# A change to a kernel

A Trainium2 kernel in Tile. Each change is traced through the code before it is run; then its result is given, and at the end why.

## The inputs

From the reference program:

~~~python
kernel_name = 'mk_recurrent_d2_jaxref_r8_3048f7'
~~~

The reference program's inputs, by name, type and shape:

~~~text
L0_attn_x: float32 [16, 512, 128]
L0_attn_w_in: float32 [256, 128]
L0_attn_b_in: float32 [256]
L0_attn_w_a: float32 [128, 1, 32]
L0_attn_b_a: float32 [128]
L0_attn_w_b: float32 [128, 1, 32]
L0_attn_b_b: float32 [128]
L0_attn_w_out: float32 [128, 256]
L0_attn_b_out: float32 [128]
L0_ffn_wqkv: float32 [2, 128, 1536]
L0_ffn_q_scale: float32 [2, 64]
L0_ffn_k_scale: float32 [2, 64]
L0_ffn_wo: float32 [2, 512, 128]
L0_ffn_ln_g: float32 [2, 128]
L0_ffn_ln_b: float32 [2, 128]
L0_ffn_w1: float32 [2, 128, 682]
L0_ffn_b1: float32 [2, 682]
L0_ffn_w2: float32 [2, 341, 128]
L0_ffn_b2: float32 [2, 128]
L1_attn_Wq: float32 [128, 128]
L1_attn_bq: float32 [128]
L1_attn_Wk: float32 [128, 128]
L1_attn_bk: float32 [128]
L1_attn_Wv: float32 [128, 128]
L1_attn_bv: float32 [128]
L1_attn_Wo: float32 [128, 128]
L1_attn_bo: float32 [128]
L1_ffn_gamma_x: float32 [128]
L1_ffn_gamma_slot: float32 [128]
L1_ffn_slot_embeds: float32 [8, 64, 128]
L1_ffn_w1: float32 [128, 512]
L1_ffn_w2: float32 [512, 128]
~~~

## The kernel

This version passes the check below. Parts that the changes do not touch are left out, as marked.

~~~python
from contextlib import ExitStack
import numpy as np
import concourse.bass as bass
import concourse.tile as tile
from concourse import mybir
from concourse.masks import make_identity
F32 = mybir.dt.float32
F32R = mybir.dt.float32r
BF = mybir.dt.bfloat16
AF = mybir.ActivationFunctionType
ALU = mybir.AluOpType
AX = mybir.AxisListType
PSUM = bass.MemoryType.PSUM
DRAM = bass.MemoryType.DRAM
T = 512
D = 128
NW = 6
WS = 96
HID = 341
CH = [(0, 128), (128, 128), (256, 85)]
BIG = 1.0e30
ISQ8 = 1.0 / float(np.sqrt(8.0))
SQ128 = float(np.sqrt(128.0))
NBUF = {
    "s0": 2, "q0": 4, "B0": 2, "hT0": 2, "wq0": 2, "rt0": 2, "kT0": 2, "qT0": 2, "y0": 3, "pt0": 2, "xi0": 3,
    "sa": 4, "qka": 2, "QSc": 3, "KSc": 3, "mmc": 1,
    "sd": 5, "ond": 1,
    "sb": 2, "Db": 1, "Cb": 1, "xrb": 2, "xTb": 1, "slb": 1, "prb": 1,
}
NPSUM = {"pq": 1, "sc": 1, "x": 1, "y": 1, "a": 1, "s1": 1, "s2": 1, "pv": 1}
TAGS = {"pq0": "pq", "pq1": "pq", "sc0": "sc", "sc1": "sc", "tr0": "x", "tr1": "y", "aA": "a", "aS1": "a", "aS2": "a", "aM": "a", "s1": "s1", "s2": "s2", "pv": "pv"}
TAIL = {
    ("aA", 2): ["tr0"], ("aA", 1): ["tr0"], ("aM", 2): ["tr1"], ("aM", 1): ["tr1"],
    ("s1", 1): ["s1", "pq0"], ("s2", 1): ["s2", "sc0"], ("s2", 2): ["s2", "sc0"],
}
TLS = True
CONV = 1.8
TOT = {"C": 204.0, "L0": 96.0, "A": 24.0, "S1": 57.0, "S2": 52.6, "M": 33.0}
PLAN = [("L0", 0.0, 0.98), ("L0b", 1.4, 0.98), ("A", 2.6, 0.5), ("S1", 3.282, 0.98), ("S2", 3.782, 0.98), ("M", 3.4, 0.95)]
def tables():
    f = np.float32
    half = np.arange(0, 64, 2, dtype=f)
    inv = f(1.0) / f(10000.0) ** (half / f(64))
    t = np.arange(T, dtype=f)
    fr = t[:, None] * inv[None, :]
    base = (half + f(0.4 * 64)) / f(1.4 * 64)
    power = (t - f(T // 2)) / f(32.0)
    sc = base[None, :] ** power[:, None]
    cos, sin = np.cos(fr), np.sin(fr)
    rot = np.stack(
        [
            np.concatenate([cos * sc, cos * sc], 1),
            np.concatenate([-sin * sc, sin * sc], 1),
            np.concatenate([cos / sc, cos / sc], 1),
            np.concatenate([-sin / sc, sin / sc], 1),
        ]
    ).astype(f)
    theta = f(10000.0) ** (-np.arange(0, 8, 2, dtype=f) / f(8))
    fr = t[:, None] * theta[None, :]
    rm = np.concatenate([np.cos(fr), np.sin(fr)], 1).astype(f)
    c, s = rm[:, ::2], rm[:, 1::2]
    rope = np.stack(
        [
            np.concatenate([c, s], 1),
            np.concatenate([-s, c], 1),
            np.concatenate([-c, -s], 1),
            np.concatenate([s, -c], 1),
        ]
    ).astype(f)
    tau = np.arange(64)[:, None]
    kap = np.arange(128)[None, :]
    ok = (kap >= tau) & (kap <= tau + 64)
    m = np.where(ok, 0.0, -BIG).astype(f)
    m0 = np.where(ok & (kap >= 64), 0.0, -BIG).astype(f)
    mask = np.zeros((128, 4, 128), f)
    for p in range(4):
        mask[:64, p] = m0 if p == 0 else m
        mask[64:, p] = m
    return rot, rope, mask.reshape(128, 512)
def bc_row(ap, parts):
    return ap.rearrange("(o d) -> o d", o=1).to_broadcast([parts, ap.shape[0]])
def body(ctx, tc, a):
    nc = tc.nc
    NB = a["x"].shape[0]
    V, S, G, PE = nc.vector, nc.scalar, nc.gpsimd, nc.tensor
    dma = nc.sync.dma_start
    bcp = NW * NB
    const = ctx.enter_context(tc.tile_pool(name="const", bufs=1))
    dram = ctx.enter_context(tc.tile_pool(name="dram", bufs=1, space=DRAM))
    psb = ctx.enter_context(tc.tile_pool(name="psB", bufs=1, space=PSUM))
    def pst(par, nm):
        g = TAGS[("s1", "s2", "aA", "pv")[par]]
        return psb.tile([128, 512], F32, tag=g, name=nm, bufs=NPSUM[g])
    s0d = dram.tile([NB, T, D], F32, name="s0d")
    xnd = dram.tile([NB, 128, 512], F32, name="xnd")
    xnTd = dram.tile([NB, 128, 512], F32, name="xnTd")
    part = dram.tile([WS // 4, bcp, 512], F32, name="part")
    ident = const.tile([128, 128], F32, name="ident")
    make_identity(nc, ident)
    identb = const.tile([128, 128], BF, name="identb")
    V.tensor_copy(identb, ident)
    mhalf = const.tile([128, 16], F32, name="mhalf")
    G.memset(mhalf, -0.5)
    def layer_stats(pool, src, par, nm):
        st = pool.tile([128, 4, 6], F32, tag=f"st{par}", name=f"st{nm}")
        mv = pool.tile([128, 4, 2], F32, tag=f"mv{par}", name=f"mv{nm}")
        for p in range(4):
            V.bn_stats(st[:, p, :], src[:, p, :])
            V.bn_aggr(mv[:, p, :], st[:, p, :])
        ve = pool.tile([128, 4], F32, tag=f"ve{par}", name=f"ve{nm}")
        V.tensor_scalar(ve, mv[:, :, 1], 1e-5, None, ALU.add)
        rs = pool.tile([128, 4], F32, tag=f"rs{par}", name=f"rs{nm}")
        G.tensor_tensor(rs, ve, mhalf[:, 0:4], ALU.pow)
        return mv, rs
    def normalise(dst, src, mv, rs):
        for p in range(4):
            V.tensor_scalar(dst[:, p, :], src[:, p, :], mv[:, p, 0:1], rs[:, p : p + 1], ALU.subtract, ALU.mult)
    def transpose4(dst, src, par, nm, eng):
        pt = pst(par, nm)
        for p in range(4):
            PE.transpose(pt[:, p * 128 : p * 128 + 128], src(p), ident)
        eng(dst, pt)
    wo = const.tile([128, 2, 4, 128], F32, name="wo")
    w1h = const.tile([128, 2, 2 * HID], F32R, name="w1h")
    w1l = const.tile([128, 2, 2 * HID], F32R, name="w1l")
    w2 = const.tile([128, 2, 3, 128], F32, name="w2")
    b1 = const.tile([128, 2, 2, 3], F32, name="b1")
    rot = const.tile([128, 2, 2, 4, 2, 64], F32, name="rot")
    maskb = const.tile([128, 512], BF, name="maskb")
    wqd = dram.tile([2, 4, 128, 2, 384], F32R, name="wqd")
    with ExitStack() as st:
        sp = st.enter_context(tc.tile_pool(name="setup", bufs=1))
        for l in range(2):
            wq = sp.tile([128, 1536], F32, name="wq", tag="wq")
            dma(out=wq, in_=a["wqkv"][l])
            wqh = sp.tile([128, 1536], F32R, name="wqh", tag="wqh")
            V.tensor_copy(wqh, wq)
            wql = sp.tile([128, 1536], F32R, name="wql", tag="wql")
            V.tensor_tensor(wql, wq, wqh.bitcast(F32), ALU.subtract)
            for k, t in enumerate((wqh, wql)):
                dma(out=wqd[l].rearrange("c p k n -> k p c n")[k].bitcast(F32), in_=t.bitcast(F32).rearrange("p (c n) -> p c n", c=4))
            dma(out=wo[:, l], in_=a["wo"][l].rearrange("(c p) d -> p c d", p=128))
            w1 = sp.tile([128, 2 * HID], F32, name="w1", tag="w1")
            dma(out=w1, in_=a["w1"][l])
            for j, (r, n) in enumerate(CH):
                dma(out=w2[:n, l, j, :], in_=a["w2"][l, r : r + n, :])
                for k in range(2):
                    dma(out=b1[:n, l, k, j : j + 1], in_=a["b1"][l, k * HID + r : k * HID + r + n].rearrange("(p o) -> p o", o=1))
            dma(out=w2[85:86, l, 2, :], in_=a["b2"][l : l + 1, :])
            lgb = sp.tile([128, 2], F32, name=f"lgb{l}")
            dma(out=lgb[:, 0:1], in_=a["ln_g"][l].rearrange("(p o) -> p o", o=1))
            dma(out=lgb[:, 1:2], in_=a["ln_b"][l].rearrange("(p o) -> p o", o=1))
            for k in range(2):
                for j, (r, n) in enumerate(CH):
                    pb = pst(j % 2, f"pb{l}{k}{j}")
                    PE.matmul(pb[:n, 0:1], w1[:, k * HID + r : k * HID + r + n], lgb[:, 1:2], start=True, stop=True)
                    V.tensor_tensor(b1[:n, l, k, j : j + 1], b1[:n, l, k, j : j + 1], pb[:n, 0:1], ALU.add)
            V.tensor_scalar(w1, w1, lgb[:, 0:1], None, ALU.mult)
            V.tensor_copy(w1h[:, l, :], w1)
            V.tensor_tensor(w1l[:, l, :], w1, w1h[:, l, :].bitcast(F32), ALU.subtract)
            qkb = sp.tile([128, 2, 64], F32, name=f"qkb{l}")
# ... lines 162 to 164 left out
            qks = sp.tile([128, 2, 64], F32, name=f"qks{l}")
            V.tensor_copy(qks[:, :, 0:32], qkb[:, :, 32:64])
            V.tensor_copy(qks[:, :, 32:64], qkb[:, :, 0:32])
            for i in range(4):
                rt = sp.tile([128, 4, 64], F32, name=f"rt{l}{i}", tag="rt", bufs=2)
                dma(out=rt, in_=a["rot"][i].rearrange("(n p) d -> p n d", p=128))
                sc = (qks if i % 2 else qkb)[:, i // 2, :]
                V.tensor_tensor(rot[:, l, i % 2, :, i // 2, :], rt, sc[:, None, :].to_broadcast([128, 4, 64]), ALU.mult)
        mf = sp.tile([128, 512], F32, name="mf")
        dma(out=mf, in_=a["mask"])
        V.tensor_copy(maskb, mf)
    wk0 = ctx.enter_context(tc.tile_pool(name="wk0", bufs=2))
    hbuf, vbuf = [], []
    for l in range(2):
        t = wk0.tile([128, 4, 128], F32, name=f"hbuf{l}", bufs=1)
# ... lines 180 to 182 left out
        for i in range(2):
            v = wk0.tile([128, 4, 128], F32, name=f"vbuf{l}{i}", bufs=1)
            vs = wk0.tile([128, 4, 128], F32, name=f"vsbuf{l}{i}", bufs=1)
# ... lines 186 to 189 left out
    mxd = dram.tile([2, 4, 2, 2048], F32R, name="mxd")
    scq = dram.tile([2, 512, 512], F32R, name="scq")
    sck = dram.tile([2, 512, 2, 512], F32R, name="sck")
    x1d = dram.tile([4, T, D], F32, name="x1d")
    pools = {"0": wk0}
    cnt = [0, 0]
    def mk(sid, b, dflt):
        def tl(shape, tag, dt=F32):
            cnt[0] += 1
            tg = f"{tag}{sid}"
            return pools[sid].tile(shape, dt, tag=tg, name=f"{tag}{sid}_{b}_{cnt[0]}", bufs=NBUF.get(tg, 2))
        def pt_(nm, tag=dflt):
            cnt[0] += 1
            alt = TAIL.get((tag, NB - b))
            if alt:
                tag = alt[cnt[1] % len(alt)]
                cnt[1] += 1
            return psb.tile([128, 512], F32, tag=TAGS[tag], name=f"{nm}{sid}_{b}_{cnt[0]}", bufs=NPSUM[TAGS[tag]])
        def quad(src, nm, tag=dflt):
            pt = pt_(nm, tag)
            for p in range(4):
                PE.transpose(pt[:, p * 128 : p * 128 + 128], src(p), ident)
            return pt
        def split(pt, tag):
            t = tl([128, 2, 512], tag, F32R)
            S.copy(t[:, 0, :], pt)
            V.tensor_tensor(t[:, 1, :], pt, t[:, 0, :].bitcast(F32), ALU.subtract)
            return t
        return tl, pt_, quad, split
    def mm3(out, lh, ll, rh, rl, start=True, stop=True):
        PE.matmul(out, lh, rh, start=start, stop=False)
        PE.matmul(out, lh, rl, start=False, stop=False)
        PE.matmul(out, ll, rh, start=False, stop=stop)
    def load_x(tl, b, tag):
        x = tl([128, 4, 128], tag)
        dma(out=x, in_=a["x"][b].rearrange("(n p) d -> p n d", p=128))
        return x
    def layer(b, l, box):
        tl, pt_, quad, split = mk("0", b, f"tr{l}")
        if l == 0:
            xf = tl([128, 4, 128], "xi")
            dma(out=xf, in_=xnd[b].rearrange("t (p d) -> t p d", p=4))
            box[b] = xf
        xf = box[b]
        def shift(src):
            h = hbuf[l]
            dma(out=h[:, :, 0:64], in_=src[:, :, 0:64])
            dma(out=h[1:128, :, 64:128], in_=src[0:127, :, 64:128])
            dma(out=h[0:1, 1:4, 64:128], in_=src[127:128, 0:3, 64:128])
            return h
        h = shift(xf)
        yield 4
        hT = split(quad(lambda p: h[:, p, :], "hT"), "hT")
        oT = tl([128, 4, 512], "B")
        yield 2
        def proj(c):
            wq = tl([128, 2, 384], "wq", F32R)
            G.dma_start(out=wq, in_=wqd[l, c])
            ss = tl([128, 4, 4], "ss")
            rt = tl([128, 4, 4, 64], "rt")
            v, vs = vbuf[l][c % 2]
            for p in range(4):
                pq = pt_("pq", f"pq{l}")
                cs = slice(p * 128, p * 128 + 128)
                mm3(pq[:, 0:384], hT[:, 0, cs], hT[:, 1, cs], wq[:, 0, :], wq[:, 1, :])
                q3 = pq[:, 0:256].rearrange("t (g d) -> t g d", g=4)
                sq = tl([128, 4, 64], "q")
                S.activation(sq, q3, AF.Square)
                S.copy(v[:, p, :], pq[:, 256:384])
                t1 = tl([128, 2, 2, 64], "q")
                V.tensor_tensor(
                    t1, pq[:, 0:256].rearrange("t (i h d) -> t i h d", i=2, h=2),
                    rot[:, l, 0, p, :, None, :].to_broadcast([128, 2, 2, 64]), ALU.mult,
                )
                t2 = tl([128, 2, 2, 2, 32], "q")
                V.tensor_tensor(
                    t2, pq[:, 0:256].rearrange("t (i h s d) -> t i h s d", i=2, h=2, s=2)[:, :, :, ::-1, :],
                    rot[:, l, 1, p].rearrange("t i (s d) -> t i s d", s=2)[:, :, None, :, :].to_broadcast([128, 2, 2, 2, 32]), ALU.mult,
                )
                V.tensor_reduce(ss[:, p, :], sq, AX.X, ALU.add)
                G.tensor_tensor(
                    rt[:, p].rearrange("t g d -> t (g d)"), t1.rearrange("t i h d -> t (i h d)"),
                    t2.rearrange("t i h s d -> t (i h s d)"), ALU.add,
                )
                yield 1.3
            dma(out=vs[0:64, 1:4], in_=v[64:128, 0:3])
            dma(out=vs[64:128], in_=v[0:64])
            ssf = ss.rearrange("t p g -> t (p g)")
            V.tensor_scalar(ssf, ssf, 1e-24, None, ALU.max)
            y = tl([128, 4, 4], "y")
            G.tensor_tensor(y.rearrange("t p g -> t (p g)"), ssf, mhalf, ALU.pow)
            G.tensor_tensor(rt[:, :, 2:4], rt[:, :, 2:4], y[:, :, 2:4, None].to_broadcast([128, 4, 2, 64]), ALU.mult)
            yield 0.5
            pj[c] = (rt, y, v, vs)
        def turn(c):
            rt, y, v, vs = pj.pop(c)
            qT = tl([128, 512], "qT")
            S.copy(qT, quad(lambda p: rt[:, p, 0:2, :].rearrange("t g d -> t (g d)"), "qT"))
            yield 1
            kT = tl([128, 512], "kT")
            S.copy(kT, quad(lambda p: rt[:, p, 2:4, :].rearrange("t g d -> t (g d)"), "kT"))
            yield 1
            pj[c] = (qT, kT, y, v, vs)
        def attend(c):
            qT, kT, y, v, vs = pj.pop(c)
            prTs = []
            for hh in range(2):
                r0 = 64 * hh
                sc = pt_("sc", f"sc{l}")
                s4 = sc.rearrange("t (p k) -> t p k", p=4)
                for u in range(8):
                    q0 = 64 * (u % 2)
                    k0 = 64 * max(u - 1, 0)
                    PE.matmul(
                        s4[q0 : q0 + 64, u // 2, :],
                        qT[r0 : r0 + 64, 64 * u : 64 * u + 64],
                        kT[r0 : r0 + 64, k0 : k0 + 128] if u else kT[r0 : r0 + 64, None, 0:64].to_broadcast([64, 2, 64]),
                        start=(u < 2), stop=False,
                    )
                PE.matmul(sc, identb, maskb, start=False, stop=True)
                yield 1.2
                m = tl([128, 4], "m")
                V.tensor_reduce(m, s4, AX.X, ALU.max, negate=True)
                V.tensor_tensor(m, m, y[:, :, hh], ALU.mult)
                pr = tl([128, 4, 128], "s")
                sm = tl([128, 4], "sm")
                for p in range(4):
                    S.activation(pr[:, p, :], s4[:, p, :], AF.Exp, bias=m[:, p : p + 1], scale=y[:, p, hh : hh + 1], accum_out=sm[:, p : p + 1])
                V.reciprocal(sm, sm)
                G.tensor_tensor(pr, pr, sm[:, :, None].to_broadcast([128, 4, 128]), ALU.mult)
                yield 1.5
                prT = tl([128, 512], "pt")
                S.copy(prT, quad(lambda p: pr[:, p, :], "prT"))
                prTs.append(prT)
                yield 1
            po = pt_("po")
            for u in range(8):
                for hh in range(2):
                    PE.matmul(
                        po[64 * hh : 64 * hh + 64, 64 * u : 64 * u + 64],
                        (v if u % 2 else vs)[:, u // 2, 64 * hh : 64 * hh + 64],
                        prTs[hh][:, 64 * u : 64 * u + 64],
                        start=True, stop=True,
                    )
            S.copy(oT[:, c, :], po)
            yield 2
        pj = {}
        yield from proj(0)
        for c in range(4):
# ... lines 339 to 341 left out
            yield from attend(c)
        pw = pt_("pw")
        for p in range(4):
            for c in range(4):
                PE.matmul(pw[:, p * 128 : p * 128 + 128], oT[:, c, p * 128 : p * 128 + 128], wo[:, l, c, :], start=(c == 0), stop=(c == 3))
        V.tensor_tensor(xf, xf, pw.rearrange("t (p d) -> t p d", p=4), ALU.add)
        yield 4
        h = shift(xf)
        yield 3
        mv, rs = layer_stats(wk0, h, "_0", f"C{b}{l}")
        hn = tl([128, 4, 128], "s")
        normalise(hn, h, mv, rs)
        yield 3
        hnT = split(quad(lambda p: hn[:, p, :], "hnT"), "hT")
        hh = tl([128, 3, 512], "B")
        G.memset(hh[64:128, 2, :], 1.0)
        yield 2
        for j, (r, n) in enumerate(CH):
            pg = pt_("pg")
            cs = slice(HID + r, HID + r + n)
            mm3(pg[:n], w1h[:, l, cs], w1l[:, l, cs], hnT[:, 0, :], hnT[:, 1, :])
            S.activation(hh[:n, j, :], pg[:n], AF.Identity, bias=b1[:n, l, 1, j : j + 1])
            yield 0.8
        S.activation(hh[:, 0:2, :], hh[:, 0:2, :], AF.Gelu)
        S.activation(hh[:85, 2, :], hh[:85, 2, :], AF.Gelu)
        for j, (r, n) in enumerate(CH):
            pa = pt_("pa")
            cs = slice(r, r + n)
            mm3(pa[:n], w1h[:, l, cs], w1l[:, l, cs], hnT[:, 0, :], hnT[:, 1, :])
            V.scalar_tensor_tensor(hh[:n, j, :], pa[:n], b1[:n, l, 0, j : j + 1], hh[:n, j, :], ALU.add, ALU.mult)
            yield 0.8
        pw = pt_("pw2")
        for p in range(4):
            for j, (r, n) in enumerate(CH):
                n1 = 86 if j == 2 else n
                PE.matmul(pw[:, p * 128 : p * 128 + 128], hh[:n1, j, p * 128 : p * 128 + 128], w2[:n1, l, j, :], start=(j == 0), stop=(j == 2))
        V.tensor_tensor(xf, xf, pw.rearrange("t (p d) -> t p d", p=4), ALU.add)
        yield 3
    def pre(b):
        g0 = box.pop(b)
        tl, pt_, quad, split = mk("a", b, "aA")
        x = load_x(tl, b, "s")
        s0 = tl([128, 4, 128], "s")
        dma(out=s0, in_=s0d[b].rearrange("(n p) d -> p n d", p=128))
        th = tl([128, 4, 128], "s")
        S.activation(th, g0, AF.Tanh, scale=0.5)
        V.scalar_tensor_tensor(th, th, 1.0, g0, ALU.add, ALU.mult)
        G.tensor_tensor(th, th, s0, ALU.mult)
        x1 = tl([128, 4, 128], "s")
        V.scalar_tensor_tensor(x1, th, 0.5, x, ALU.mult, ALU.add)
        dma(out=x1d[b % 4].rearrange("(n p) d -> p n d", p=128), in_=x1)
        yield 3
        mv, rs = layer_stats(pools["a"], x1, "_a", f"D{b}")
        xn1 = tl([128, 4, 128], "s")
        normalise(xn1, x1, mv, rs)
        nn = tl([128, 4], "nn")
        V.tensor_tensor(nn, mv[:, :, 1], rs, ALU.mult)
        V.tensor_tensor(nn, nn, rs, ALU.mult)
        V.tensor_scalar(nn, nn, 128.0, 1e-24, ALU.mult, ALU.max)
        rr = tl([128, 4], "rr")
        G.tensor_tensor(rr, nn, mhalf[:, 0:4], ALU.pow)
# ... lines 403 to 409 left out
        xnT = tl([128, 512], "s")
        S.copy(xnT, quad(lambda p: xn1[:, p, :], "xnT"))
        yield 1
        qk = [tl([128, 4, 128], "qk") for _ in range(2)]
        Vt = Vts[b % 2]
        for p in range(4):
            py = pt_("py")
            PE.matmul(py[:, :384], xnT[:, p * 128 : p * 128 + 128], wl1, start=True, stop=True)
            yb = tl([128, 48, 4, 2], "s")
            V.tensor_tensor(yb.rearrange("t h i e -> t (h i e)"), py[:, :384], bl1, ALU.add)
            t1 = tl([128, 48, 2, 4], "s")
            t2 = tl([128, 48, 2, 4], "s")
            for k_, t in ((0, t1), (1, t2)):
                G.tensor_tensor(
                    t, yb[:, :, None, :, k_].to_broadcast([128, 48, 2, 4]),
                    rope[:, k_, p].rearrange("t (a i) -> t a i", a=2)[:, None, :, :].to_broadcast([128, 48, 2, 4]), ALU.mult,
                )
            t1f = t1.rearrange("t h a i -> t (h a i)")
            t2f = t2.rearrange("t h a i -> t (h a i)")
            for i in range(2):
                G.tensor_tensor(qk[i][:, p, :], t1f[:, 128 * i : 128 * i + 128], t2f[:, 128 * i : 128 * i + 128], ALU.add)
            G.tensor_tensor(
                Vt[:, p, 0:144].rearrange("t (h r) -> t h r", r=9)[:, :, 0:8], t1f[:, 256:384].rearrange("t (h i) -> t h i", i=8),
                t2f[:, 256:384].rearrange("t (h i) -> t h i", i=8), ALU.add,
            )
            yield 2
# ... lines 436 to 450 left out
    def first(b):
        tl, pt_, quad, split = mk("c", b, "aS1")
        for G_ in range(4):
            QS = tl([128, 512], "QS", F32R)
            KS = tl([128, 2, 512], "KS", F32R)
# ... lines 456 to 459 left out
            for qt in range(4):
                for g in range(4):
                    sc = pt_("s1", "s1")
                    r0 = 64 * (g // 2)
                    PE.matmul(sc, QS[r0 : r0 + 64, qt * 128 : qt * 128 + 128], KS[r0 : r0 + 64, g % 2, :], start=True, stop=True)
                    V.tensor_reduce(mx[:, g, qt : qt + 1], sc, AX.X, ALU.max)
                    yield 0.7
            pm = pt_("pm")
            PE.transpose(pm[:16, 0:128], mx.rearrange("t g q -> t (g q)"), ident)
            mm = tl([16, 2, 128], "mm", F32R)
            S.activation(mm[:, 0, :], pm[:16, 0:128], AF.Copy, scale=-1.0)
            V.scalar_tensor_tensor(mm[:, 1, :], pm[:16, 0:128], -1.0, mm[:, 0, :].bitcast(F32), ALU.mult, ALU.subtract)
            dst = mxd[b % 2, G_]
# ... lines 473 to 477 left out
    def second(b):
        tl, pt_, quad, split = mk("d", b, "aS2")
        on = tl([128, 4, 2, 4, 2, 8], "on")
        Vt = Vts[b % 2]
        for G_ in range(4):
            QS, KS = qks.pop((b, G_))
            pv = pt_("pv", "pv")
            for kt in range(4):
                es = []
                for g in range(4):
                    sc = pt_("s2", "s2")
                    r0 = 64 * (g // 2)
                    PE.matmul(sc, KS[r0 : r0 + 64, g % 2, kt * 128 : kt * 128 + 128], QS[r0 : r0 + 64, :], start=True, stop=True)
                    e = tl([128, 512], "s")
                    S.activation(e, sc, AF.Exp, scale=ISQ8)
                    es.append(e)
                    yield 0.6
                for g in range(4):
                    hd = 8 * (g % 2) + 2 * G_ + g // 2
                    q = 2 * (g % 2) + g // 2
                    PE.matmul(
                        pv[32 * q : 32 * q + 32, :], Vt[:, kt, 9 * hd : 9 * hd + 32], es[g],
                        start=(kt == 0), stop=(kt == 3),
                    )
            ou = tl([128, 512], "s")
            S.copy(ou, pv)
            yield 0.5
            pu4 = quad(lambda p: ou[:, p * 128 : p * 128 + 128], "pu").rearrange("t (p g r) -> t p g r", p=4, g=4)
            ri = tl([128, 4, 4], "ri1")
            V.reciprocal(ri, pu4[:, :, :, 8])
            V.tensor_tensor(
                on[:, :, :, G_].rearrange("t p s h r -> t p s (h r)"), pu4[:, :, :, 0:8],
                ri[:, :, :, None].to_broadcast([128, 4, 4, 8]), ALU.mult,
            )
            yield 0.8
        x1 = tl([128, 4, 128], "s")
        dma(out=x1, in_=x1d[b % 4].rearrange("(n p) d -> p n d", p=128))
        o5 = on.rearrange("t p s a h (i e) -> t p (s a h) i e", e=2)
        t1 = tl([128, 4, 16, 2, 4], "s")
        t2 = tl([128, 4, 16, 2, 4], "s")
        for k_, t in ((0, t1), (1, t2)):
            for hf in range(2):
                G.tensor_tensor(
                    t[:, :, :, hf, :], o5[:, :, :, :, k_],
                    rope[:, 2 + k_, :, None, 4 * hf : 4 * hf + 4].to_broadcast([128, 4, 16, 4]), ALU.mult,
                )
        ao = tl([128, 4, 128], "s")
        G.tensor_tensor(ao.rearrange("t p c -> t (p c)"), t1.rearrange("t p h a i -> t (p h a i)"), t2.rearrange("t p h a i -> t (p h a i)"), ALU.add)
        yield 3
        aoT = tl([128, 512], "s")
        S.copy(aoT, quad(lambda p: ao[:, p, :], "aoT"))
        pw = pt_("pwo")
        for p in range(4):
            PE.matmul(pw[:, p * 128 : p * 128 + 128], aoT[:, p * 128 : p * 128 + 128], wol1, start=True, stop=True)
        s1 = tl([128, 4, 128], "s")
        V.tensor_tensor(s1, pw.rearrange("t (p d) -> t p d", p=4), bol1[:, None, :].to_broadcast([128, 4, 128]), ALU.add)
        yield 2
        Cx, prx = prs.pop(b)
        for s2 in range(2):
            pu = pt_("puo")
            for i in range(2):
                p = 2 * s2 + i
                for st_ in range(4):
                    PE.matmul(pu[:, i * 129 : i * 129 + 129], Cx[:, st_, p * 128 : p * 128 + 128], prx[:, st_, :], start=(st_ == 0), stop=(st_ == 3))
            u3 = pu[:, 0:258].rearrange("s (i d) -> s i d", i=2)
            rc = tl([128, 2], "rc")
            V.reciprocal(rc, u3[:, :, 128])
            V.tensor_scalar(rc, rc, 0.5, None, ALU.mult)
            th = tl([128, 2, 128], "s")
            for i in range(2):
                S.activation(th[:, i, :], u3[:, i, 0:128], AF.Tanh, scale=rc[:, i : i + 1])
            V.scalar_tensor_tensor(th, th, 1.0, u3[:, :, 0:128], ALU.add, ALU.mult)
            G.tensor_tensor(th, th, s1[:, 2 * s2 : 2 * s2 + 2, :], ALU.mult)
            for i in range(2):
                V.scalar_tensor_tensor(x1[:, 2 * s2 + i, :], th[:, i, :], rc[:, i : i + 1], x1[:, 2 * s2 + i, :], ALU.mult, ALU.add)
            yield 2
        dma(out=a["out"][b].rearrange("(n p) d -> p n d", p=128), in_=x1)
        yield 0
    def moe(b, xrs, prs):
        xr = xrs.pop(b)
        tl, pt_, quad, split = mk("b", b, "aM")
        xrT = split(quad(lambda p: xr[:, p, 0:128], "xrT"), "xT")
        yield 1
        Dx = tl([128, 4, 512], "D")
        for k_ in range(4):
            pl = pt_("plT")
            cs = slice(k_ * 128, k_ * 128 + 128)
            mm3(pl, seh[:, cs], sel[:, cs], xrT[:, 0, :], xrT[:, 1, :])
            m = tl([128, 1], "m")
            V.tensor_reduce(m, pl, AX.X, ALU.max, negate=True)
            e = tl([128, 512], "s")
            S.activation(e, pl, AF.Exp, bias=m)
            pe = pt_("plTT")
            for p in range(4):
                PE.transpose(pe[:, p * 128 : p * 128 + 128], e[:, p * 128 : p * 128 + 128], ident)
            S.copy(Dx[:, :, cs], pe.rearrange("t (p s) -> t p s", p=4))
            yield 2
        sl = tl([128, 4, 128], "sl")
        for s2 in range(2):
            psl = pt_("psl")
            for i in range(2):
                st_ = 2 * s2 + i
                for p in range(4):
                    PE.matmul(psl[:, i * 129 : i * 129 + 129], Dx[:, p, st_ * 128 : st_ * 128 + 128], xr[:, p, :], start=(p == 0), stop=(p == 3))
            rc = tl([128, 2], "rc")
            V.reciprocal(rc, psl[:, 0:258].rearrange("s (i d) -> s i d", i=2)[:, :, 128])
            for i in range(2):
                S.activation(sl[:, 2 * s2 + i, :], psl[:, i * 129 : i * 129 + 128], AF.Copy, scale=rc[:, i : i + 1])
            yield 2
        slT = tl([128, 512], "s")
        S.copy(slT, quad(lambda p: sl[:, p, :], "slT"))
        yield 1
        hf_ = tl([128, 4, 512], "D")
        for j in range(4):
            ph = pt_("ph")
            PE.matmul(ph, wf1[:, j * 128 : j * 128 + 128], slT, start=True, stop=True)
            S.copy(hf_[:, j, :], ph)
            yield 1
        S.activation(hf_, hf_, AF.Gelu)
        yield 1
        prx = tl([128, 4, 129], "pr")
        G.memset(prx[:, :, 128:129], 1.0)
        pp = pt_("pp")
        for st_ in range(4):
            for j in range(4):
                PE.matmul(pp[:, st_ * 128 : st_ * 128 + 128], hf_[:, j, st_ * 128 : st_ * 128 + 128], wf2[:, j, :], start=(j == 0), stop=(j == 3))
        S.copy(prx[:, :, 0:128], pp.rearrange("s (a d) -> s a d", a=4))
        Cx = tl([128, 4, 512], "C")
        for p in range(4):
            pl = pt_("pl")
            cs = slice(p * 128, p * 128 + 128)
            mm3(pl, xrT[:, 0, cs], xrT[:, 1, cs], seh, sel)
            m = tl([128, 1], "m")
            V.tensor_reduce(m, pl, AX.X, ALU.max, negate=True)
            e = tl([128, 512], "s")
            S.activation(e, pl, AF.Exp, bias=m)
            pe = pt_("plT")
            for k_ in range(4):
                PE.transpose(pe[:, k_ * 128 : k_ * 128 + 128], e[:, k_ * 128 : k_ * 128 + 128], ident)
            S.copy(Cx[:, :, cs], pe.rearrange("s (k t) -> s k t", k=4))
            yield 2
        prs[b] = (Cx, prx)
        yield 4
    def conv():
        with ExitStack() as st:
            big = st.enter_context(tc.tile_pool(name="big", bufs=1))
            wk = st.enter_context(tc.tile_pool(name="wk", bufs=2))
            winT = big.tile([128, 256], F32, name="winT")
            dma(out=winT, in_=a["w_inT"])
            binb = big.tile([128, 2, 128], F32, name="binb")
            for k in range(2):
                dma(out=binb[:, :, 64 * k : 64 * k + 64], in_=bc_row(a["b_in"], 128).rearrange("p (k c j) -> p k c j", k=2, c=2)[:, k])
            bab = big.tile([bcp, 2, 128], F32, name="bab")
            dma(out=bab[:, 0, :], in_=bc_row(a["b_a"], bcp))
            dma(out=bab[:, 1, :], in_=bc_row(a["b_b"], bcp))
            woutT = big.tile([128, 2, 128], F32, name="woutT")
# ... lines 634 to 636 left out
            boutb = big.tile([bcp, 128], F32, name="boutb")
            dma(out=boutb, in_=bc_row(a["b_out"], bcp))
            Z = big.tile([128, 128, WS], F32, name="Z")
            xnTs = []
            for i in range(2):
                t = big.tile([128, 32 + T + 64], F32, name=f"xnTp{i}")
                V.memset(t, 0.0)
                xnTs.append(t)
            for ck in range(2):
                wc = winT.rearrange("p (k c j) -> p c k j", k=2, c=2)[:, ck]
                for b in range(NB):
                    xnT = xnTs[b % 2]
                    if ck == 0:
                        xt = wk.tile([128, 4, 128], F32, tag="xA", name=f"xA{b}")
# ... lines 651 to 653 left out
                        dma(out=xnd[b], in_=xt.rearrange("t p d -> t (p d)"))
                        pt = pst(2 + b % 2, f"ptA{b}")
                        for p in range(4):
                            PE.transpose(pt[:, p * 128 : p * 128 + 128], xt[:, p, :], ident)
                        S.copy(xnT[:, 32 : 32 + T], pt)
                        dma(out=xnTd[b], in_=xnT[:, 32 : 32 + T])
                    else:
                        dma(out=xnT[:, 32 : 32 + T], in_=xnTd[b])
                    for w2 in range(2):
                        pz = pst(w2, f"pz{ck}_{b}_{w2}")
                        for i in range(3):
                            w = 3 * w2 + i
                            PE.matmul(pz[:, i * 128 : i * 128 + 128], xnT[:, WS * w : WS * w + 128], wc, start=True, stop=True)
                        V.tensor_tensor(
                            Z[:, :, :bcp].rearrange("r c (w b) -> r w c b", b=NB)[:, 3 * w2 : 3 * w2 + 3, :, b],
                            pz[:, 0:384].rearrange("r (w c) -> r w c", w=3),
                            binb[:, ck][:, None, :].to_broadcast([128, 3, 128]),
                            ALU.add,
                        )
                    yield 1.7 if ck else 2.5
                G.memset(Z[0:32, :, 0:NB], 0.0)
                for g in range(13):
                    c0 = 5 * g
                    n = min(5, 64 - c0)
                    tp = wk.tile([128, 2, 5, WS], F32, tag="toep", name=f"toep{ck}_{g}")
                    res = []
                    for k, nm in enumerate(("wpad_a", "wpad_b")):
# ... lines 681 to 684 left out
                        for j in range(n):
                            PE.matmul(pc[:bcp, j * WS : (j + 1) * WS], Z[:, 64 * k + c0 + j, :bcp], tp[:, k, j, :], start=True, stop=True)
                        cv = wk.tile([bcp, 5, WS], F32, tag=f"cv{k}", name=f"cv{ck}_{g}_{k}", bufs=1)
                        V.tensor_tensor(
# ... lines 689 to 693 left out
                        th = wk.tile([bcp, 5, WS], F32, tag=f"th{k}", name=f"th{ck}_{g}_{k}", bufs=1)
# ... lines 695 to 702 left out
                for q in range(WS // 4):
# ... lines 704 to 707 left out
                    yt = wk.tile([128, 4, bcp], F32, tag="yt", name=f"yt{ck}_{q}")
                    S.copy(yt, ptv)
                    so = wk.tile([bcp, 512], F32, tag="so", name=f"so{ck}_{q}")
# ... lines 711 to 730 left out
    def late():
        nonlocal rope, wl1, bl1, wol1, bol1, wf1, wf2, seh, sel
        const2 = ctx.enter_context(tc.tile_pool(name="const2", bufs=1))
        pers = ctx.enter_context(tc.tile_pool(name="pers", bufs=1))
        for i in range(2):
            Vt = pers.tile([128, 4, 168], F32, name=f"Vt{i}")
            G.memset(Vt, 1.0)
            Vts.append(Vt)
        wk1 = ctx.enter_context(tc.tile_pool(name="wk1", bufs=2))
        for k in "abcd":
            pools[k] = wk1
        def tmp(shape, nm):
            return wk1.tile(shape, F32, tag="sa", name=nm, bufs=NBUF["sa"])
# ... lines 744 to 756 left out
        rope = const2.tile([128, 4, 4, 8], F32, name="rope")
        wl1 = const2.tile([128, 384], F32, name="wl1")
        bl1 = const2.tile([128, 384], F32, name="bl1")
        wol1 = const2.tile([128, 128], F32, name="wol1")
        bol1 = const2.tile([128, 128], F32, name="bol1")
        wf1 = const2.tile([128, 512], F32, name="wf1")
        wf2 = const2.tile([128, 4, 128], F32, name="wf2")
        seh = const2.tile([128, 512], F32R, name="seh")
        sel = const2.tile([128, 512], F32R, name="sel")
# ... lines 766 to 770 left out
        dma(out=wol1, in_=a["WoT"])
        dma(out=bol1, in_=bc_row(a["bo"], 128))
        dma(out=wf1, in_=a["wf1"])
        dma(out=wf2, in_=a["wf2"].rearrange("(j p) d -> p j d", p=128))
        gx = const2.tile([128, 2], F32, name="gx")
        dma(out=gx[:, 0:1], in_=a["gamma_x"].rearrange("(p o) -> p o", o=1))
        dma(out=gx[:, 1:2], in_=a["gamma_slot"].rearrange("(p o) -> p o", o=1))
        V.tensor_scalar(wf1, wf1, gx[:, 0:1], None, ALU.mult)
        gg = const2.tile([128, 1], F32, name="gg")
        V.tensor_tensor(gg, gx[:, 0:1], gx[:, 1:2], ALU.mult)
        se = tmp([128, 4, 128], "se")
        dma(out=se, in_=a["slots"].rearrange("(n p) d -> p n d", p=128))
        sq = tmp([128, 4, 128], "sesq")
        ss = const2.tile([128, 4], F32, name="sess")
# ... lines 785 to 787 left out
        sr = const2.tile([128, 4], F32, name="sesr")
# ... lines 789 to 798 left out
    box, xrs, prs = {}, {}, {}
# ... lines 800 to 818 left out
    rot, rope, mask = tables()
    def wpad(n):
        w = np.asarray(inputs[n])
        return np.pad(w.reshape(w.shape[0], w.shape[2]), ((0, 0), (96, 96)))
# ... lines 823 to 859 left out
def program(arrays):
    import concourse.bacc as bacc
    nc = bacc.Bacc("TRN2", target_bir_lowering=False, num_devices=1)
    a = {}
    named = {}
    for k, v in arrays.items():
        named[f"in_{k}_dram"] = v
        a[k] = nc.dram_tensor(f"in_{k}_dram", v.shape, mybir.dt.from_np(v.dtype), kind="ExternalInput").ap()
    a["out"] = nc.dram_tensor("out_0_dram", arrays["x"].shape, F32, kind="ExternalOutput").ap()
    with tile.TileContext(nc, schedule_with_timeline_sim=TLS) as tc, ExitStack() as ctx:
        body(ctx, tc, a)
    return nc, named
def kernel(**inputs):
    from concourse.bass_utils import run_bass_kernel_spmd
    nc, named = program(arrays_of(inputs))
    r = run_bass_kernel_spmd(nc, [named], core_ids=[0])
    return r.results[0]["out_0_dram"]
~~~

## The check

Each version is built for the chip and then run in the instruction-level simulator with its race detector on. The run must end, and the outputs must be finite and agree with the reference within bounds. A version can fail by a data race, a semaphore race, a deadlock, NaN or inf, wrong values, a read of memory that it has not written, or a refusal by the build. The simulator fills memory that was never written with NaN and refuses most reads of bytes that still belong to an earlier tile. Tile gives a tile its slot at its first write; tiles of one tag take their slots in the order in which the code first writes them, while other ready work may be reordered; a deadlock over slots is found when the kernel is built.

## Change 1, to the kernel above

~~~diff
--- before.py
+++ after.py
@@ -25,7 +25,7 @@
     "s0": 2, "q0": 4, "B0": 2, "hT0": 2, "wq0": 2, "rt0": 2, "kT0": 2, "qT0": 2, "y0": 3, "pt0": 2, "xi0": 3,
     "sa": 4, "qka": 2, "QSc": 3, "KSc": 3, "mmc": 1,
     "sd": 5, "ond": 1,
-    "sb": 2, "Db": 1, "Cb": 1, "xrb": 2, "xTb": 1, "slb": 1, "prb": 1,
+    "sb": 3, "Db": 1, "gmb": 1, "xrb": 2, "xTb": 1, "slb": 1, "prb": 1,
 }
 NPSUM = {"pq": 1, "sc": 1, "x": 1, "y": 1, "a": 1, "s1": 1, "s2": 1, "pv": 1}
 TAGS = {"pq0": "pq", "pq1": "pq", "sc0": "sc", "sc1": "sc", "tr0": "x", "tr1": "y", "aA": "a", "aS1": "a", "aS2": "a", "aM": "a", "s1": "s1", "s2": "s2", "pv": "pv"}
@@ -35,7 +35,7 @@
 }
 TLS = True
 CONV = 1.8
-TOT = {"C": 204.0, "L0": 96.0, "A": 24.0, "S1": 57.0, "S2": 52.6, "M": 33.0}
+TOT = {"C": 204.0, "L0": 93.0, "A": 24.0, "S1": 57.0, "S2": 52.6, "M": 33.0}
 PLAN = [("L0", 0.0, 0.98), ("L0b", 1.4, 0.98), ("A", 2.6, 0.5), ("S1", 3.282, 0.98), ("S2", 3.782, 0.98), ("M", 3.4, 0.95)]
 def tables():
     f = np.float32
@@ -146,7 +146,10 @@
                 dma(out=w2[:n, l, j, :], in_=a["w2"][l, r : r + n, :])
                 for k in range(2):
                     dma(out=b1[:n, l, k, j : j + 1], in_=a["b1"][l, k * HID + r : k * HID + r + n].rearrange("(p o) -> p o", o=1))
-            dma(out=w2[85:86, l, 2, :], in_=a["b2"][l : l + 1, :])
+            b2 = sp.tile([1, 128], F32, name=f"b2{l}")
+            dma(out=b2, in_=a["b2"][l : l + 1, :])
+            V.tensor_scalar(b2, b2, 0.0625, None, ALU.mult)
+            dma(out=w2[85:86, l, 2, :], in_=b2)
             lgb = sp.tile([128, 2], F32, name=f"lgb{l}")
             dma(out=lgb[:, 0:1], in_=a["ln_g"][l].rearrange("(p o) -> p o", o=1))
             dma(out=lgb[:, 1:2], in_=a["ln_b"][l].rearrange("(p o) -> p o", o=1))
@@ -237,9 +240,20 @@
             dma(out=h[1:128, :, 64:128], in_=src[0:127, :, 64:128])
             dma(out=h[0:1, 1:4, 64:128], in_=src[127:128, 0:3, 64:128])
             return h
-        h = shift(xf)
-        yield 4
-        hT = split(quad(lambda p: h[:, p, :], "hT"), "hT")
+        yield 1
+        if l == 0:
+            hs = tl([128, 512], "s")
+            G.memset(hs[64:128, 0:1], 0.0)
+            dma(out=hs[0:64, :], in_=xnTd[b, 0:64])
+            dma(out=hs[64:128, 1:512], in_=xnTd[b, 64:128, 0:511])
+        else:
+            hs = pt_("hT")
+            PE.matmul(hs[64:128, 0:1], ident[0:64, 64:128], ident[0:64, 0:1], start=True, stop=True)
+            for p in range(4):
+                n = 128 if p < 3 else 127
+                PE.transpose(hs[0:64, p * 128 : p * 128 + 128], xf[:, p, 0:64], ident)
+                PE.matmul(hs[64:128, p * 128 + 1 : p * 128 + 1 + n], xf[:n, p, 64:128], ident[:n, :n], start=True, stop=True)
+        hT = split(hs, "hT")
         oT = tl([128, 4, 512], "B")
         yield 2
         def proj(c):
@@ -248,30 +262,31 @@
             ss = tl([128, 4, 4], "ss")
             rt = tl([128, 4, 4, 64], "rt")
             v, vs = vbuf[l][c % 2]
-            for p in range(4):
-                pq = pt_("pq", f"pq{l}")
-                cs = slice(p * 128, p * 128 + 128)
-                mm3(pq[:, 0:384], hT[:, 0, cs], hT[:, 1, cs], wq[:, 0, :], wq[:, 1, :])
-                q3 = pq[:, 0:256].rearrange("t (g d) -> t g d", g=4)
-                sq = tl([128, 4, 64], "q")
-                S.activation(sq, q3, AF.Square)
-                S.copy(v[:, p, :], pq[:, 256:384])
-                t1 = tl([128, 2, 2, 64], "q")
+            for p2 in range(0, 4, 2):
+                qk = tl([128, 2, 256], "q")
+                for i in range(2):
+                    p = p2 + i
+                    pq = pt_("pq", f"pq{l}")
+                    cs = slice(p * 128, p * 128 + 128)
+                    mm3(pq[:, 0:384], hT[:, 0, cs], hT[:, 1, cs], wq[:, 0, :], wq[:, 1, :])
+                    S.copy(qk[:, i, :], pq[:, 0:256])
+                    S.copy(v[:, p, :], pq[:, 256:384])
+                    yield 1.3
+                ps = slice(p2, p2 + 2)
                 V.tensor_tensor(
-                    t1, pq[:, 0:256].rearrange("t (i h d) -> t i h d", i=2, h=2),
-                    rot[:, l, 0, p, :, None, :].to_broadcast([128, 2, 2, 64]), ALU.mult,
+                    rt[:, ps].rearrange("t p (i h) d -> t p i h d", i=2), qk.rearrange("t p (i h d) -> t p i h d", i=2, h=2),
+                    rot[:, l, 0, ps, :, None, :].to_broadcast([128, 2, 2, 2, 64]), ALU.mult,
                 )
-                t2 = tl([128, 2, 2, 2, 32], "q")
+                t2 = tl([128, 2, 2, 2, 2, 32], "q")
                 V.tensor_tensor(
-                    t2, pq[:, 0:256].rearrange("t (i h s d) -> t i h s d", i=2, h=2, s=2)[:, :, :, ::-1, :],
-                    rot[:, l, 1, p].rearrange("t i (s d) -> t i s d", s=2)[:, :, None, :, :].to_broadcast([128, 2, 2, 2, 32]), ALU.mult,
+                    t2, qk.rearrange("t p (i h s d) -> t p i h s d", i=2, h=2, s=2)[:, :, :, :, ::-1, :],
+                    rot[:, l, 1, ps].rearrange("t p i (s d) -> t p i s d", s=2)[:, :, :, None, :, :].to_broadcast([128, 2, 2, 2, 2, 32]), ALU.mult,
                 )
-                V.tensor_reduce(ss[:, p, :], sq, AX.X, ALU.add)
-                G.tensor_tensor(
-                    rt[:, p].rearrange("t g d -> t (g d)"), t1.rearrange("t i h d -> t (i h d)"),
-                    t2.rearrange("t i h s d -> t (i h s d)"), ALU.add,
-                )
-                yield 1.3
+                sq = tl([128, 8, 64], "q")
+                S.activation(sq, qk.rearrange("t p (g d) -> t (p g) d", d=64), AF.Square)
+                V.tensor_reduce(ss[:, ps, :].rearrange("t p g -> t (p g)"), sq, AX.X, ALU.add)
+                rf = rt[:, ps].rearrange("t p g d -> t (p g d)")
+                G.tensor_tensor(rf, rf, t2.rearrange("t p i h s d -> t (p i h s d)"), ALU.add)
             dma(out=vs[0:64, 1:4], in_=v[64:128, 0:3])
             dma(out=vs[64:128], in_=v[0:64])
             ssf = ss.rearrange("t p g -> t (p g)")
@@ -354,7 +369,7 @@
         yield 3
         hnT = split(quad(lambda p: hn[:, p, :], "hnT"), "hT")
         hh = tl([128, 3, 512], "B")
-        G.memset(hh[64:128, 2, :], 1.0)
+        G.memset(hh[64:128, 2, :], 16.0)
         yield 2
         for j, (r, n) in enumerate(CH):
             pg = pt_("pg")
@@ -362,8 +377,7 @@
             mm3(pg[:n], w1h[:, l, cs], w1l[:, l, cs], hnT[:, 0, :], hnT[:, 1, :])
             S.activation(hh[:n, j, :], pg[:n], AF.Identity, bias=b1[:n, l, 1, j : j + 1])
             yield 0.8
-        S.activation(hh[:, 0:2, :], hh[:, 0:2, :], AF.Gelu)
-        S.activation(hh[:85, 2, :], hh[:85, 2, :], AF.Gelu)
+        S.activation(hh, hh, AF.Gelu)
         for j, (r, n) in enumerate(CH):
             pa = pt_("pa")
             cs = slice(r, r + n)
@@ -532,25 +546,11 @@
         s1 = tl([128, 4, 128], "s")
         V.tensor_tensor(s1, pw.rearrange("t (p d) -> t p d", p=4), bol1[:, None, :].to_broadcast([128, 4, 128]), ALU.add)
         yield 2
-        Cx, prx = prs.pop(b)
-        for s2 in range(2):
-            pu = pt_("puo")
-            for i in range(2):
-                p = 2 * s2 + i
-                for st_ in range(4):
-                    PE.matmul(pu[:, i * 129 : i * 129 + 129], Cx[:, st_, p * 128 : p * 128 + 128], prx[:, st_, :], start=(st_ == 0), stop=(st_ == 3))
-            u3 = pu[:, 0:258].rearrange("s (i d) -> s i d", i=2)
-            rc = tl([128, 2], "rc")
-            V.reciprocal(rc, u3[:, :, 128])
-            V.tensor_scalar(rc, rc, 0.5, None, ALU.mult)
-            th = tl([128, 2, 128], "s")
-            for i in range(2):
-                S.activation(th[:, i, :], u3[:, i, 0:128], AF.Tanh, scale=rc[:, i : i + 1])
-            V.scalar_tensor_tensor(th, th, 1.0, u3[:, :, 0:128], ALU.add, ALU.mult)
-            G.tensor_tensor(th, th, s1[:, 2 * s2 : 2 * s2 + 2, :], ALU.mult)
-            for i in range(2):
-                V.scalar_tensor_tensor(x1[:, 2 * s2 + i, :], th[:, i, :], rc[:, i : i + 1], x1[:, 2 * s2 + i, :], ALU.mult, ALU.add)
-            yield 2
+        gm, rc = prs.pop(b)
+        G.tensor_tensor(s1, s1, gm, ALU.mult)
+        for p in range(4):
+            V.scalar_tensor_tensor(x1[:, p, :], s1[:, p, :], rc[:, p : p + 1], x1[:, p, :], ALU.mult, ALU.add)
+        yield 2
         dma(out=a["out"][b].rearrange("(n p) d -> p n d", p=128), in_=x1)
         yield 0
     def moe(b, xrs, prs):
@@ -602,7 +602,8 @@
             for j in range(4):
                 PE.matmul(pp[:, st_ * 128 : st_ * 128 + 128], hf_[:, j, st_ * 128 : st_ * 128 + 128], wf2[:, j, :], start=(j == 0), stop=(j == 3))
         S.copy(prx[:, :, 0:128], pp.rearrange("s (a d) -> s a d", a=4))
-        Cx = tl([128, 4, 512], "C")
+        gm = tl([128, 4, 128], "gm")
+        rc = tl([128, 4], "rg")
         for p in range(4):
             pl = pt_("pl")
             cs = slice(p * 128, p * 128 + 128)
@@ -611,13 +612,20 @@
             V.tensor_reduce(m, pl, AX.X, ALU.max, negate=True)
             e = tl([128, 512], "s")
             S.activation(e, pl, AF.Exp, bias=m)
-            pe = pt_("plT")
-            for k_ in range(4):
-                PE.transpose(pe[:, k_ * 128 : k_ * 128 + 128], e[:, k_ * 128 : k_ * 128 + 128], ident)
-            S.copy(Cx[:, :, cs], pe.rearrange("s (k t) -> s k t", k=4))
+            ct = tl([128, 512], "s")
+            S.copy(ct, quad(lambda k_: e[:, k_ * 128 : k_ * 128 + 128], "plT"))
             yield 2
-        prs[b] = (Cx, prx)
-        yield 4
+            pu = pt_("puo")
+            for st_ in range(4):
+                PE.matmul(pu[:, 0:129], ct[:, st_ * 128 : st_ * 128 + 128], prx[:, st_, :], start=(st_ == 0), stop=(st_ == 3))
+            V.reciprocal(rc[:, p : p + 1], pu[:, 128:129])
+            V.tensor_scalar(rc[:, p : p + 1], rc[:, p : p + 1], 0.5, None, ALU.mult)
+            th = gm[:, p, :]
+            S.activation(th, pu[:, 0:128], AF.Tanh, scale=rc[:, p : p + 1])
+            V.scalar_tensor_tensor(th, th, 1.0, pu[:, 0:128], ALU.add, ALU.mult)
+            yield 1
+        prs[b] = (gm, rc)
+        yield 2
     def conv():
         with ExitStack() as st:
             big = st.enter_context(tc.tile_pool(name="big", bufs=1))
~~~

### Trace

1. Hunks in order.
- NBUF: "sb" 2→3, "Cb" dropped, "gmb": 1 added.
- TOT["L0"] 96→93, an interleaving weight.
- Setup: b2 goes through a [1,128] tile, is scaled by 0.0625, then is moved by DMA to `w2[85:86, l, 2, :]`.
- layer head: `shift` plus `quad` replaced. l=0 loads `hs` (tag s0) from `xnTd`. l=1 builds `hs` in PSUM (tag tr1 → bank group "y").
- proj: two p per trip, `qk`/`t2`/`sq` in tag q0, writes `rt[:, ps]`.
- `hh` memset 1.0→16.0; a single Gelu over all of `hh`.
- second: combine loop removed, reads `gm`, `rc`.
- moe: `Cx` removed; `ct`, `pu`, `gm` (gmb), `rc` (rgb) added.

2. Bias path. `w2` row 85 holds b2/16. `hh[85, 2, :]` is 16.0 after the memset; the Identity activation writes only `hh[:85, 2]`. Gelu(16)=16 to fp32 precision, and 16·b2/16=b2. The `scalar_tensor_tensor` writes only `[:n]`, so row 85 survives to `hh[:n1=86]`. Is every byte read by the wide Gelu written? j=0,1 cover 128 rows; j=2 has rows 0..84 from the activation and 64..127 from the memset. All 128×3×512 elements have a writer.

3. l=0 head. Who writes `xnTd[b]`? conv, at ck==0: `dma(out=xnTd[b], in_=xnT[:, 32 : 32 + T])`, right after `dma(out=xnd[b], ...)` and before the `yield 2.5`. Both writes are emitted in one uninterrupted segment, so wherever the read of `xnd[b]` follows its write in program order, the read of `xnTd[b]`, one yield later, does too. The driver is left out. Contents: `xnTd[b][d, p*128+t] = xt[t, p, d]`. The old shift gave feature rows 0..63 unshifted and rows 64..127 delayed one token. The new DMAs give `hs[64:128, 1:512] = xnTd[b, 64:128, 0:511]`, and column 0 gets the memset zero. The initial value of `hbuf[0, 0, 64:128]` is in left-out lines 180 to 182. Coverage of `hs` is complete: 64×512 + 64×1 + 64×511.

4. `split(hs, "hT")` with `hs` in SBUF: `V.tensor_tensor(t[:,1,:], pt, t[:,0,:].bitcast(F32))` now has two SBUF inputs, both starting at partition 0, so the same quadrant. Tag s0 has 2 slots; `hs` is freed after the split, well before `pr` of that layer.

5. l=1 head, values. `ident[0:64, 64:128]` is all zero, so column 0 of `hs[64:128]` gets 0. Trip p=0: columns 1..128 receive `xf[k, 0, 64+m]` at column 1+k. p=2: columns 257..384. p=3: n=127, columns 385..511, contraction over 127 partitions on both operands. Token 128p+k lands at column 128p+k+1, which is the shift. The transposes fill `hs[0:64]` columns 0..511, with `xf[:, p, 0:64]` as [128,64] and `ident` as [128,128]. Every write is its own group with start set. The Trainium skill's "PSUM — Partial Sum Buffer" states that such a start clears bits and leaves data alone, so earlier columns stay readable.

6. l=1 head, bank use. The same page warns that TensorE writes from different row tiles may not be in one bank together, and measured the collision within one bank × quadrant. Tile gives two TensorE instructions queue order only. The zero matmul contracts over partitions 0..63, a row tile at row 0, and writes quadrants 2–3. Its next neighbour, the transpose, writes quadrants 0–1 and contracts over rows 0..127. The following matmul writes quadrants 2–3 and also starts at row 0. All three occupy array rows 0..63 in common and start at tile row 0, so none is a different row tile of one tiling mode. The Trainium skill's "TensorE: Matmul & The Clock Gate" has MATMULs starting and ending in program order. The tile position matches: operands at partition 0, output at partition 64. The output start at column 1 is byte offset 4, aligned for fp32. The ScalarE and VectorE reads in `split` share a bank and are serialised by Tile within the tensor.

7. proj, slots. Per p2 trip the q0 tiles are `qk`, `t2`, `sq`, each 512 fp32 = 2048 B per partition, against 1024 B before. With 4 slots, trip p2=0 takes 3. Trip p2=2's `qk` takes the fourth, and its `t2` needs one of the first trip's three tiles released, whose readers were all emitted earlier. The yields sit inside the i loop, where a generator holds only `qk`. With two layer generators interleaved, the order can be qk_A, qk_B, t2_A, sq_A, then t2_B. That last tile needs any slot; qk_A is freed once its three readers run, and those already hold slots. No cycle forms.

8. proj, operand shapes. First multiply: `rt[:, ps]` viewed [t,p,i,h,d]. `rot[:, l, 0, ps, :, None, :]` has steps p=128, i=64, h=0, d=1; p and i merge, leaving three free dims. Second multiply: the `qk` view is [t,p,i,h,s,d] with steps 256,128,64,−32,1, and p,i,h merge into 8×64, leaving three. The `rot` view has steps p=128, i=64, h=0, s=32, d=1; (p,i) and (s,d) merge, leaving three. The passing form [t,i,h,s,d] already had four written free dims. The new one has five written dims and fits only after merging. The Trainium skill's "SBUF — State Buffer" names a 4-D layout for operands; whether the builder merges before checking, the Trainium skill does not say. The rearranges `"t p g -> t (p g)"` on `ss[:, ps, :]` and `"t p g d -> t (p g d)"` on `rt[:, ps]` group contiguous slices. `ss` groups stay ordered (p, g). `G.tensor_tensor(rf, rf, t2)` reads SBUF only.

9. moe and second. `e` and `ct` share "sb" with 3 slots; `ct` is written from a PSUM transpose of `e`, so at most two are live. PSUM tag "a" has one slot: `pl` is freed after Exp, `plT` after the copy, `pu` after the `scalar_tensor_tensor`, and no PSUM tile is held across a yield. `ct[s, k*128+t]` equals the old `Cx[s, k, p*128+t]`. `pu[:, 128]` uses the ones column of `prx`. The formula is (tanh(rc·u)+1)·u·s1·rc + x1, as before. `gm` has one slot, like `Cb`, and is first written slightly later in moe and last read slightly earlier in second, so the slot order is no tighter. `rc` (rgb) has the default 2 slots. The stt has one PSUM input.

10. Space. q0 grows 4×1024 = 4096 B and sb grows 2048 B. gm adds 2048 B plus a small rc, and Cb frees 8192 B, so the late phase is about level. During conv only the +4096 B applies. The total needs left-out tiles and cannot be formed.

11. Yields. L0: head 4→1, proj unchanged at 4×1.3, so 96→93 agrees. M: 4×2+4=12 becomes 4×3+2=14 with TOT 33 unchanged. S2 loses 2 with 52.6 unchanged. `prs.pop(b)` depends on the left-out driver emitting moe(b) first; the assignment of `prs[b]` shifts by four units of 33.

12. Weighing. No printed line gives a certain fault. The possible ones rank as follows: a build refusal on the six-dimensional operands or on the 4 KiB growth, then the pacing of M against S2, then the mixed-size matmuls into `hs`. The riskiest new access is the PSUM `hs`, closed for coverage by `n = 128 if p < 3 else 127` together with the zero matmul on column 0. The forecast is a pass.

Verdict before the run: it passes the check (chance of passing: 66 in 100).

### Result

The version passed the check.

## Why change 1 passed

A near version deadlocked:

~~~text
DeadlockException: Deadlock detected!
Tile prb_1_1948_10380 (needed by I-10381, InstMemset from kernel.py::592) is waiting for a slot of tag 'prb' of pool 'wk1' (bufs=1); all of that tag's slots are held by prb_0_1293_7972.
Tile xrb_3_2425_12124 (needed by I-12125, InstMemset from kernel.py::412) is waiting for a slot of tag 'xrb' of pool 'wk1' (bufs=2); all of that tag's slots are held by xrb_1_1115_7314, xrb_2_1770_9716.
Tile plb_0_1331_8113 (needed by I-8114, InstMatmult from kernel.py::223) is waiting for a slot of tag 'a' of pool 'psB' (bufs=1); all of that tag's slots are held by puob_0_1297_7994.
[cut]
~~~

From that version to this one (the hunks that bear on the fault; 3 others are left out):

~~~diff
--- before.py
+++ after.py
@@ -598,29 +605,24 @@
         gm = tl([128, 4, 128], "gm")
         rc = tl([128, 4], "rg")
-        for s2 in range(2):
+        for p in range(4):
+            pl = pt_("pl")
+            cs = slice(p * 128, p * 128 + 128)
+            mm3(pl, xrT[:, 0, cs], xrT[:, 1, cs], seh, sel)
+            m = tl([128, 1], "m")
+            V.tensor_reduce(m, pl, AX.X, ALU.max, negate=True)
+            e = tl([128, 512], "s")
+            S.activation(e, pl, AF.Exp, bias=m)
+            ct = tl([128, 512], "s")
+            S.copy(ct, quad(lambda k_: e[:, k_ * 128 : k_ * 128 + 128], "plT"))
+            yield 2
             pu = pt_("puo")
-            u3 = pu[:, 0:258].rearrange("s (i d) -> s i d", i=2)
-            for i in range(2):
-                p = 2 * s2 + i
-                pl = pt_("pl")
-                cs = slice(p * 128, p * 128 + 128)
-                mm3(pl, xrT[:, 0, cs], xrT[:, 1, cs], seh, sel)
-                m = tl([128, 1], "m")
-                V.tensor_reduce(m, pl, AX.X, ALU.max, negate=True)
-                e = tl([128, 512], "s")
-                S.activation(e, pl, AF.Exp, bias=m)
-                ct = tl([128, 512], "s")
-                S.copy(ct, quad(lambda k_: e[:, k_ * 128 : k_ * 128 + 128], "plT"))
-                yield 2
-                for st_ in range(4):
-                    PE.matmul(u3[:, i, :], ct[:, st_ * 128 : st_ * 128 + 128], prx[:, st_, :], start=(st_ == 0), stop=(st_ == 3))
-            V.reciprocal(rc[:, 2 * s2 : 2 * s2 + 2], u3[:, :, 128])
-            V.tensor_scalar(rc[:, 2 * s2 : 2 * s2 + 2], rc[:, 2 * s2 : 2 * s2 + 2], 0.5, None, ALU.mult)
-            th = gm[:, 2 * s2 : 2 * s2 + 2, :]
-            for i in range(2):
-                p = 2 * s2 + i
-                S.activation(th[:, i, :], u3[:, i, 0:128], AF.Tanh, scale=rc[:, p : p + 1])
-            V.scalar_tensor_tensor(th, th, 1.0, u3[:, :, 0:128], ALU.add, ALU.mult)
-            yield 2
+            for st_ in range(4):
+                PE.matmul(pu[:, 0:129], ct[:, st_ * 128 : st_ * 128 + 128], prx[:, st_, :], start=(st_ == 0), stop=(st_ == 3))
+            V.reciprocal(rc[:, p : p + 1], pu[:, 128:129])
+            V.tensor_scalar(rc[:, p : p + 1], rc[:, p : p + 1], 0.5, None, ALU.mult)
+            th = gm[:, p, :]
+            S.activation(th, pu[:, 0:128], AF.Tanh, scale=rc[:, p : p + 1])
+            V.scalar_tensor_tensor(th, th, 1.0, pu[:, 0:128], ALU.add, ALU.mult)
+            yield 1
         prs[b] = (gm, rc)
         yield 2
~~~

The most fragile place is the combine loop moved into `moe`. `pl`, `plT` and `puo` all take the default tag "aM", which `TAGS` maps to "a" with `NPSUM` `"a": 1`; for the last two batches `TAIL` maps them to "y", also one slot. The rule comes from the description of the check and the message: a tile takes a slot at its first write, and the next tile of a one-slot tag waits while it is held; each of these tiles holds it until its last access, here a read, so these three must never be live together.

Here `pu = pt_("puo")` stands inside `for p in range(4)`, after `S.copy(ct, quad(...))`. Its last reader, `V.scalar_tensor_tensor(th, th, 1.0, pu[:, 0:128], ...)`, is in the same trip, before the next `pl`.

The near version kept one `pu` for two values of `i`. The matmuls into `u3[:, i, :]` at i=0 took the slot, its readers came after the `i` loop, and i=1 needed `pl` first. The message names this pair: `plb_0_1331_8113` waits for tag 'a', held by `puob_0_1297_7994`. `prb_0_1293_7972` stays held because the stuck i=1 matmuls read `prx`; the `xrb` wait likely follows from the same stall. The build found the cycle, so no program existed.

The folded bias also holds: 16.0 × 0.0625 = 1, and Gelu keeps 16. Behaviour on a chip: not run.

The trace in hindsight. One clause is too wide: step 9's "no PSUM tile is held across a yield" holds for the tiles of tag "a", but `pv` in `second`, on its own tag, is held across the `yield 0.6` of later `kt` trips. Step 9 decided it: one slot for "a", with `pl`, `plT` and `pu` each released before the next is written. It omitted the `TAIL` move to "y", and step 12 named `hs` as riskiest while the near run failed on this slot.

The pass settles the five-free-dim operands of step 8, the space of step 10 and the pacing of step 11; the `moe` yields now sum to 33, matching `TOT["M"]`, against 31 before.

Steps 3 and 11 rested on the left-out driver, and step 3 also on the left-out `hbuf` initial value. Step 5 assumed a start flag on `PE.transpose` that is not printed. Step 6's bank argument stays open for the chip: not run.

To carry over. When an accumulation is moved into a loop whose PSUM tiles share a one-slot tag, check that the accumulator's last reader is emitted before the next tile of that tag is first written.
